# A change to a kernel

A Trainium2 kernel in Tile for eight cores. Each change is traced through the code before it is run; then its result is given, and at the end why.

## The inputs

From the reference program:

~~~python
kernel_name = 'mk_adj_resnorm_d1_adj_r2_5f6a17'
_drawn_inputs = setup_float32
def setup_float32(seed: int=0):
    np.random.seed(seed)
    _w = jnp.asarray
    def _rec_inputs():
        import jax
        import jax.numpy as jnp
        _gk = jax.random.key(0)
        x = -9.806e-05 + 1 * jax.random.normal(jax.random.fold_in(_gk, 1), (2048, 128), jnp.float32)
        _a = jax.random.bernoulli(jax.random.fold_in(_gk, 2), 0.00195312, (2048, 2048))
        _a = jnp.logical_or(_a, jnp.swapaxes(_a, -1, -2))
        _a = jnp.logical_or(_a, jnp.eye(2048, dtype=bool))
        _af = _a.astype(jnp.float32)
        _af = _af * jax.random.uniform(jax.random.fold_in(_gk, 3), (2048, 2048), jnp.float32, 0.05, 1)
        adj = _af
        return (x, adj)
    x, adj = _rec_inputs()
    def _L0_gnn_setup():
        import jax, jax.numpy as jnp
        import numpy as np
        N_NODE = 2048
        N_FEA_IN = 128
        N_FEA_OUT = 128
        key = jax.random.key(0)
        k_x, k_a, k_w, k_att = jax.random.split(key, 4)
        stdv_w = 1.0 / np.sqrt(N_FEA_OUT)
        stdv_a = 1.0 / np.sqrt(2 * N_FEA_OUT)
        X = jax.random.normal(k_x, (N_NODE, N_FEA_IN), dtype=jnp.float32)
        A = jax.random.uniform(k_a, (N_NODE, N_NODE), dtype=jnp.float32)
        W = jax.random.uniform(k_w, (N_FEA_IN, N_FEA_OUT), minval=-stdv_w, maxval=stdv_w, dtype=jnp.float32)
        a = jax.random.uniform(k_att, (1, 2 * N_FEA_OUT), minval=-stdv_a, maxval=stdv_a, dtype=jnp.float32)
        return {'X': X, 'A': A, 'W': W, 'a': a}
    _L0_gnn_all = _L0_gnn_setup()
    _L0_gnn_in = {k: v for k, v in _L0_gnn_all.items() if k in ('W', 'a')}
    del _L0_gnn_all
    return {'x': x, 'adj': adj, 'L0_gnn_W': _L0_gnn_in['W'], 'L0_gnn_a': _L0_gnn_in['a']}
def setup_float32(seed=0):
    import zlib
    import numpy as np
    out = dict(_drawn_inputs(seed))
    spreads = {}
    factors = {}
    for name, (base, spread) in spreads.items():
        noise = np.random.default_rng([zlib.crc32(name.encode()), seed]).standard_normal(out[name].shape)
        drawn = base * np.exp(spread * noise) if base else spread * noise
        out[name] = jnp.asarray(drawn.astype(out[name].dtype))
    for name, factor in factors.items():
        out[name] = (out[name] * factor).astype(out[name].dtype)
    return out
def setup_inputs():
    return {k: jnp.asarray(v).astype(jnp.bfloat16) for k, v in setup_float32(0).items()}
~~~

## The kernel

This version passes the check below.

~~~python
import concourse.bass as bass
from concourse import mybir
from concourse.masks import make_identity
F32 = mybir.dt.float32
BF16 = mybir.dt.bfloat16
ALU = mybir.AluOpType
ACT = mybir.ActivationFunctionType
N, F, P, C = 2048, 128, 128, 8
NT = N // P
R = N // C
GROUP = [list(range(8))]
def input_shard_spec():
    return {"adj": (("core_a", "core_b", "hbm"), None)}
def kernel(tc, ins, outs):
    nc = tc.nc
    x, adj, w, a = ins["x"], ins["adj"], ins["L0_gnn_W"], ins["L0_gnn_a"]
    out = outs[0]
    pid = nc.sync.partition_id()
    with (
        tc.sbuf_pool(name="const", bufs=1) as cp,
        tc.sbuf_pool(name="work", bufs=3) as wp,
        tc.sbuf_pool(name="att", bufs=6) as ap,
        tc.psum_pool(name="pb", bufs=6) as pb,
        tc.psum_pool(name="pT", bufs=1) as pT,
        tc.psum_pool(name="pH", bufs=1) as pH,
    ):
        nc.scalar.preload_act_table_set("natural_log_exp_and_others")
        ident = cp.tile([P, P], BF16, name="ident")
        make_identity(nc, ident[:])
        ones = cp.tile([P, P], BF16, name="ones")
        nc.gpsimd.memset(ones[:], 1.0)
        tiny = cp.tile([P, 1], F32, name="tiny")
        nc.gpsimd.memset(tiny[:], 1.2e-38)
        eps = cp.tile([P, 1], F32, name="eps")
        nc.gpsimd.memset(eps[:], 1e-5)
        w_sb = cp.tile([P, F], BF16, name="w_sb")
        a_sb = cp.tile([P, 2 * F], BF16, name="a_sb")
        x_sb = cp.tile([P, NT, F], BF16, name="x_sb")
        a_rows = [cp.tile([P, N], BF16, name=f"a_rows{h}") for h in range(2)]
        xo = cp.tile([P, 2, F], BF16, name="xo")
        xv = x[:, :].rearrange("(r p h) f -> p r (h f)", p=P, h=2)
        xs = x_sb[:].rearrange("p (r h) f -> p r (h f)", h=2)
        av = adj[:, :].rearrange("(p h) k -> p h k", h=2)
        nc.sync.dma_start(out=xs[:, 0:4, :], in_=xv[:, 0:4, :])
        nc.scalar.dma_start(out=a_sb[:], in_=a[0:1, :].broadcast_to([P, 2 * F]))
        nc.sync.dma_start(out=w_sb[:], in_=w[:, :])
        nc.scalar.dma_start(out=xs[:, 4:8, :], in_=xv[:, 4:8, :])
        nc.sync.dma_start(out=a_rows[0][:, 0:1024], in_=av[:, 0, 0:1024])
        nc.sync.dma_start(out=a_rows[0][:, 1024:2048], in_=av[:, 0, 1024:2048])
        nc.sync.dma_start(out=a_rows[1][:], in_=av[:, 1, :])
        nc.sync.dma_start(out=xo[:], in_=x[bass.ds(pid * R, R), :].rearrange("(p h) f -> p h f", h=2))
        warm = cp.tile([P, 512], BF16, name="warm")
        nc.vector.memset(warm[:], 1.0)
        wa = cp.tile([P, 2], F32, name="wa")
        scr = cp.tile([P, 2, F], F32, name="scr")
        wac_b = cp.tile([P, P], BF16, name="wac_b")
        war_b = cp.tile([P, P], BF16, name="war_b")
        wab = cp.tile([P, 2], BF16, name="wab")
        xT = cp.tile([P, NT, P], BF16, name="xT")
        vb = cp.tile([P, N], BF16, name="vb")
        r1 = cp.tile([P, NT], F32, name="r1")
        wk = cp.tile([P, NT], F32, name="wk")
        vj = cp.tile([P, NT], F32, name="vj")
        s_ps = pT.tile([P, NT, 2], F32, name="T")
        def heat(n):
            dummy = pb.tile([P, 512], F32, name="bank")
            for _ in range(n):
                nc.tensor.matmul(dummy[:], lhsT=warm[:, 0:P], rhs=warm[:], start=True, stop=True)
        def x_flip(q):
            tp = pb.tile([P, 4, P], BF16, name="bank")
            for t in range(4):
                nc.tensor.transpose(tp[:, t, :], x_sb[:, 4 * q + t, :], ident[:])
            return tp
        def x_take(q, tp):
            dst = xT[:, 4 * q:4 * q + 4, :]
            nc.vector.tensor_copy(dst, tp[:])
        def wa_half(i):
            sl = slice(F, 2 * F) if i == 0 else slice(0, F)
            nc.vector.scalar_tensor_tensor(
                out=scr[:, i, :], in0=w_sb[:], scalar=1.0, in1=a_sb[:, sl],
                op0=ALU.mult, op1=ALU.mult, accum_out=wa[:, i:i + 1])
        def s_mm(q):
            for t in range(4 * q, 4 * q + 4):
                nc.tensor.matmul(s_ps[:, t, :], lhsT=xT[:, t, :], rhs=wab[:], start=True, stop=True)
        def v_mm(q):
            vps = pb.tile([P, 512], F32, name="bank")
            nc.tensor.matmul(vps[:], lhsT=wac_b[:], rhs=xT[:, 4 * q:4 * q + 4, :].rearrange("p t f -> p (t f)"), start=True, stop=True)
            nc.scalar.activation(vb[:, 512 * q:512 * q + 512], vps[:], ACT.Exp, scale=0.99)
        def r_exp(sl):
            nc.scalar.activation(r1[:, sl], s_ps[:, sl, 0], ACT.Exp)
            nc.scalar.activation(wk[:, sl], s_ps[:, sl, 0], ACT.Exp, scale=0.01)
        aT = cp.tile([P, 2, NT, P], BF16, name="aT")
        def a_col(h, t):
            r, hh = divmod(t, 2)
            return a_rows[h][:, R * r + hh:R * r + hh + 2 * P - 1:2]
        def load_aT(h, q, eng):
            tp = pb.tile([P, 4, P], BF16, name="bank")
            for t in range(4):
                nc.tensor.transpose(tp[:, t, :], a_col(h, 4 * q + t), ident[:])
            if eng == 0:
                nc.vector.tensor_copy(aT[:, h, 4 * q:4 * q + 4, :], tp[:])
            elif eng == 2:
                nc.vector.tensor_copy(aT[:, h, 4 * q:4 * q + 4, :], tp[:])
            else:
                nc.scalar.copy(aT[:, h, 4 * q:4 * q + 4, :], tp[:])
        g = cp.tile([P, NT, N], BF16, name="g")
        def g_first(q):
            sl = slice(512 * q, 512 * q + 512)
            nc.vector.tensor_scalar(g[:, 0, sl], vb[:, sl], r1[:, 0:1], wk[:, 0:1], op0=ALU.mult, op1=ALU.max)
        xw = cp.tile([P, NT, F], BF16, name="xw")
        def load_xw(q):
            xp = pb.tile([P, 4, F], F32, name="bank")
            for t in range(4):
                nc.tensor.matmul(xp[:, t, :], lhsT=xT[:, 4 * q + t, :], rhs=w_sb[:], start=True, stop=True)
            nc.scalar.copy(xw[:, 4 * q:4 * q + 4, :], xp[:])
        order = tc.manual_schedule(engines={mybir.EngineType.PE})
        order.__enter__()
        with tc.manual_schedule(engines={mybir.EngineType.DVE, mybir.EngineType.Activation}):
            heat(4)
            t0, t1 = x_flip(0), x_flip(1)
            wa_half(1)
            nc.scalar.activation(wac_b[:], ones[:], ACT.Copy, scale=wa[:, 1:2])
            x_take(0, t0)
            x_take(1, t1)
            wa_half(0)
            nc.vector.tensor_copy(wab[:], wa[:])
            v_mm(0)
            v_mm(1)
            t2, t3 = x_flip(2), x_flip(3)
            x_take(2, t2)
            x_take(3, t3)
            s_mm(0)
            r_exp(slice(0, 4))
            load_aT(0, 0, 1)
            g_first(0)
            v_mm(2)
            v_mm(3)
            g_first(1)
            s_mm(1)
            s_mm(2)
            s_mm(3)
            r_exp(slice(4, 16))
            g_first(2)
            g_first(3)
            nc.scalar.activation(vj[:], s_ps[:, :, 1], ACT.Exp, scale=0.99)
            nc.vector.tensor_scalar(war_b[:], ones[:], wa[:, 0:1], None, op0=ALU.mult)
        def own_rows():
            tp = pb.tile([P, 2, P], BF16, name="bank")
            for h in range(2):
                nc.tensor.transpose(tp[:, h, :], xo[:, h, :], ident[:])
            nc.scalar.copy(xoT[:], tp[:])
        def own_exps():
            so = pb.tile([P, 2 + R], F32, name="bank")
            for h in range(2):
                nc.tensor.matmul(so[:, h:h + 1], lhsT=xoT[:, h, :], rhs=wab[:, 0:1], start=True, stop=True)
            nc.tensor.matmul(so[:, 2:2 + R], lhsT=war_b[:], rhs=xoT[:].rearrange("p h f -> p (h f)"), start=True, stop=True)
            nc.scalar.activation(wi[:], so[:, 0:2], ACT.Exp, scale=0.01)
            nc.scalar.activation(ub[:].rearrange("p h f -> p (h f)"), so[:, 2:2 + R], ACT.Exp, scale=0.99)
        xoT = cp.tile([P, 2, P], BF16, name="xoT")
        wi = cp.tile([P, 2], F32, name="wi")
        ub = cp.tile([P, 2, P], BF16, name="ub")
        extra = {(0, 11): lambda: load_aT(0, 1, 1), (1, 0): lambda: load_aT(0, 2, 1), (2, 0): lambda: load_aT(0, 3, 1),
                 (3, 0): own_rows, (4, 0): own_exps}
        for q in range(4):
            extra[(5 + 2 * q, 0)] = lambda q=q: load_aT(1, q, 1)
            extra[(6 + 2 * q, 0)] = lambda q=q: load_xw(q)
        nps0 = [pb.tile([P, 4, P], F32, name="bank") for _ in range(4)]
        for k in range(NT):
            if k > 0:
                nc.vector.tensor_scalar(g[:, k, :], vb[:], r1[:, k:k + 1], wk[:, k:k + 1], op0=ALU.mult, op1=ALU.max)
            for j in range(NT):
                nc.tensor.matmul(nps0[j // 4][:, j % 4, :], lhsT=g[:, k, j * P:(j + 1) * P], rhs=aT[:, 0, k, :],
                                 start=(k == 0 and j % 4 == 0), stop=(k == NT - 1), skip_group_check=True)
                if (k, j) in extra:
                    extra[(k, j)]()
        gt = [cp.tile([P, NT, P], BF16, name=f"gt{h}") for h in range(2)]
        for h in range(2):
            for j in range(NT):
                nc.gpsimd.tensor_scalar(gt[h][:, j, :], ub[:, h, :], vj[:, j:j + 1], 1.0, op0=ALU.mult, op1=ALU.max)
        T_ps = [None, None]
        tm = [None, None]
        def att(h, j0, n, nps):
            sq = wp.tile([P, 4, P], F32, name="sq")[:, 0:n, :]
            nc.scalar.activation(sq, nps, ACT.Square)
            nc.scalar.activation(sq, sq, ACT.Ln, bias=tiny[:])
            e = wp.tile([P, 4, P], BF16, name="e")[:, 0:n, :]
            nc.scalar.activation(e, sq, ACT.Exp, scale=-1.0)
            gn = wp.tile([P, 4, P], BF16, name="gn")[:, 0:n, :]
            nc.vector.tensor_tensor(gn, nps, gt[h][:, j0:j0 + n, :], op=ALU.mult)
            at = ap.tile([P, 4, P], BF16, name="at")
            nc.vector.tensor_tensor(at[:, 0:n, :], gn, e, op=ALU.mult)
            return at
        def add_T(h, j0, n, at):
            for jj in range(n):
                j = j0 + jj
                nc.tensor.matmul(T_ps[h][:], lhsT=at[:, jj, :], rhs=xw[:, j, :], start=(j == 0), stop=(j == NT - 1))
        def num1(j0, n):
            nps = pb.tile([P, 4, P], F32, name="bank")
            for jj in range(n):
                j = j0 + jj
                for k in range(NT):
                    nc.tensor.matmul(nps[:, jj, :], lhsT=g[:, k, j * P:(j + 1) * P], rhs=aT[:, 1, k, :],
                                     start=(k == 0), stop=(k == NT - 1))
            return att(1, j0, n, nps[:, 0:n, :])
        tall = [cp.tile([P, C, F], BF16, name=f"tall{h}") for h in range(2)]
        every = cp.tile([P, C, 2 * F], BF16, name="every")
        with tc.collective(replica_groups=GROUP, shared_outs=[tall[0][:], tall[1][:], every[:]], sems=3) as cc:
            def send_T(h):
                tm[h] = cp.tile([P, F], BF16, name=f"tm{h}")
                nc.vector.tensor_scalar(tm[h][:], T_ps[h][:], wi[:, h:h + 1], None, op0=ALU.mult)
                inc = cc.remote_dma_broadcast_einops(tall[h][:], tm[h][:], remote_sem=cc.sems[h], repeat="R p f -> S p R f")
                cc.wait_inc(cc.sems[h], inc, acquire=[tall[h][:]])
            def add_H(h):
                for m in range(2):
                    if h == 0:
                        nc.tensor.matmul(H[m][:], lhsT=ident[:], rhs=xo[:, m, :], start=True, stop=False, skip_group_check=True)
                    for r in range(C):
                        nc.tensor.matmul(H[m][:], lhsT=aT[:, m, 2 * r + h, :], rhs=tall[h][:, r, :],
                                         start=False, stop=(h == 1 and r == C - 1), skip_group_check=True)
            T_ps[0] = pT.tile([P, F], F32, name="T")
            a0 = [att(0, 4 * q, 4, nps0[q][:]) for q in range(4)]
            b0 = num1(0, 4)
            add_T(0, 0, 4, a0[0])
            add_T(0, 4, 4, a0[1])
            b1 = num1(4, 4)
            add_T(0, 8, 4, a0[2])
            add_T(0, 12, 4, a0[3])
            send_T(0)
            b2 = num1(8, 4)
            T_ps[1] = pT.tile([P, F], F32, name="T")
            add_T(1, 0, 4, b0)
            b3 = num1(12, 2)
            add_T(1, 4, 4, b1)
            b4 = num1(14, 1)
            add_T(1, 8, 4, b2)
            b5 = num1(15, 1)
            add_T(1, 12, 2, b3)
            H = [pH.tile([P, F], F32, name="H"), pb.tile([P, F], F32, name="bank")]
            add_H(0)
            add_T(1, 14, 1, b4)
            add_T(1, 15, 1, b5)
            send_T(1)
            heat(7)
            add_H(1)
            order.__exit__(None, None, None)
            st = cp.tile([P, 2, 6], F32, name="st")
            mv = cp.tile([P, 2, 2], F32, name="mv")
            rs = cp.tile([P, 2], F32, name="rs")
            ob = cp.tile([P, 2, F], BF16, name="ob")
            for h in range(2):
                nc.vector.bn_stats(st[:, h, :], H[h][:])
                nc.vector.bn_aggr(mv[:, h, :], st[:, h, :])
                nc.scalar.activation(rs[:, h:h + 1], mv[:, h, 1:2], ACT.Ln, bias=eps[:])
                nc.scalar.activation(rs[:, h:h + 1], rs[:, h:h + 1], ACT.Exp, scale=-0.5)
                nc.vector.tensor_scalar(ob[:, h, :], H[h][:], mv[:, h, 0:1], rs[:, h:h + 1], op0=ALU.subtract, op1=ALU.mult)
            inc = cc.remote_dma_broadcast_einops(every[:], ob[:].rearrange("p h f -> p (h f)"), remote_sem=cc.sems[2], repeat="R p f -> S p R f")
            cc.wait_inc(cc.sems[2], inc, acquire=[every[:]])
        nc.sync.dma_start(out=out[:, :].rearrange("(r p h) f -> p r (h f)", p=P, h=2), in_=every[:])
~~~

## The check

Each version is built for the chip and then run in the instruction-level simulator with its race detector on. The run must end, and the outputs must be finite and agree with the reference within bounds. A version can fail by a data race, a semaphore race, a deadlock, NaN or inf, wrong values, a read of memory that it has not written, or a refusal by the build. The simulator fills memory that was never written with NaN and refuses most reads of bytes that still belong to an earlier tile. Tile gives a tile its slot at its first write; tiles of one tag take their slots in the order in which the code first writes them, while other ready work may be reordered; a deadlock over slots is found when the kernel is built.

## Change 1, to the kernel above

~~~diff
--- before.py
+++ after.py
@@ -1,28 +1,27 @@
-import concourse.bass as bass
 from concourse import mybir
 from concourse.masks import make_identity
 F32 = mybir.dt.float32
 BF16 = mybir.dt.bfloat16
 ALU = mybir.AluOpType
 ACT = mybir.ActivationFunctionType
+ENG = mybir.EngineType
 N, F, P, C = 2048, 128, 128, 8
 NT = N // P
 R = N // C
+PK = 68
 GROUP = [list(range(8))]
 def input_shard_spec():
-    return {"adj": (("core_a", "core_b", "hbm"), None)}
+    return {"adj": (("core_a", "core_b", "hbm"), None), "x": (("core_a", "core_b", "hbm"), None)}
 def kernel(tc, ins, outs):
     nc = tc.nc
     x, adj, w, a = ins["x"], ins["adj"], ins["L0_gnn_W"], ins["L0_gnn_a"]
     out = outs[0]
-    pid = nc.sync.partition_id()
     with (
         tc.sbuf_pool(name="const", bufs=1) as cp,
         tc.sbuf_pool(name="work", bufs=3) as wp,
         tc.sbuf_pool(name="att", bufs=6) as ap,
-        tc.psum_pool(name="pb", bufs=6) as pb,
+        tc.psum_pool(name="pb", bufs=7) as pb,
         tc.psum_pool(name="pT", bufs=1) as pT,
-        tc.psum_pool(name="pH", bufs=1) as pH,
     ):
         nc.scalar.preload_act_table_set("natural_log_exp_and_others")
         ident = cp.tile([P, P], BF16, name="ident")
@@ -33,152 +32,64 @@
         nc.gpsimd.memset(tiny[:], 1.2e-38)
         eps = cp.tile([P, 1], F32, name="eps")
         nc.gpsimd.memset(eps[:], 1e-5)
+        warm = cp.tile([P, 512], BF16, name="warm")
+        nc.vector.memset(warm[:], 1.0)
+        mine = cp.tile([P, 2, PK], F32, name="mine")
+        nc.vector.memset(mine[:], 0.0)
         w_sb = cp.tile([P, F], BF16, name="w_sb")
         a_sb = cp.tile([P, 2 * F], BF16, name="a_sb")
-        x_sb = cp.tile([P, NT, F], BF16, name="x_sb")
         a_rows = [cp.tile([P, N], BF16, name=f"a_rows{h}") for h in range(2)]
         xo = cp.tile([P, 2, F], BF16, name="xo")
-        xv = x[:, :].rearrange("(r p h) f -> p r (h f)", p=P, h=2)
-        xs = x_sb[:].rearrange("p (r h) f -> p r (h f)", h=2)
         av = adj[:, :].rearrange("(p h) k -> p h k", h=2)
-        nc.sync.dma_start(out=xs[:, 0:4, :], in_=xv[:, 0:4, :])
+        nc.sync.dma_start(out=w_sb[:], in_=w[:, :])
         nc.scalar.dma_start(out=a_sb[:], in_=a[0:1, :].broadcast_to([P, 2 * F]))
-        nc.sync.dma_start(out=w_sb[:], in_=w[:, :])
-        nc.scalar.dma_start(out=xs[:, 4:8, :], in_=xv[:, 4:8, :])
+        nc.sync.dma_start(out=xo[:], in_=x[:, :].rearrange("(p h) f -> p h f", h=2))
         nc.sync.dma_start(out=a_rows[0][:, 0:1024], in_=av[:, 0, 0:1024])
         nc.sync.dma_start(out=a_rows[0][:, 1024:2048], in_=av[:, 0, 1024:2048])
-        nc.sync.dma_start(out=a_rows[1][:], in_=av[:, 1, :])
-        nc.sync.dma_start(out=xo[:], in_=x[bass.ds(pid * R, R), :].rearrange("(p h) f -> p h f", h=2))
-        warm = cp.tile([P, 512], BF16, name="warm")
-        nc.vector.memset(warm[:], 1.0)
+        nc.sync.dma_start(out=a_rows[1][:, 0:1024], in_=av[:, 1, 0:1024])
         wa = cp.tile([P, 2], F32, name="wa")
         scr = cp.tile([P, 2, F], F32, name="scr")
         wac_b = cp.tile([P, P], BF16, name="wac_b")
         war_b = cp.tile([P, P], BF16, name="war_b")
         wab = cp.tile([P, 2], BF16, name="wab")
-        xT = cp.tile([P, NT, P], BF16, name="xT")
-        vb = cp.tile([P, N], BF16, name="vb")
-        r1 = cp.tile([P, NT], F32, name="r1")
-        wk = cp.tile([P, NT], F32, name="wk")
-        vj = cp.tile([P, NT], F32, name="vj")
-        s_ps = pT.tile([P, NT, 2], F32, name="T")
-        def heat(n):
+        xoT = cp.tile([P, 2, P], BF16, name="xoT")
+        gall = cp.tile([P, 2, C, PK], F32, name="gall")
+        wi = cp.tile([P, 2], F32, name="wi")
+        ub = cp.tile([P, 2, P], BF16, name="ub")
+        xwo = cp.tile([P, 2, F], BF16, name="xwo")
+        xw = cp.tile([P, C, 2 * F], BF16, name="xw")
+        aT = cp.tile([P, 2, NT, P], BF16, name="aT")
+        g = cp.tile([P, NT, N], BF16, name="g")
+        gt = [cp.tile([P, NT, P], BF16, name=f"gt{h}") for h in range(2)]
+        tall = [cp.tile([P, C, F], BF16, name=f"tall{h}") for h in range(2)]
+        every = cp.tile([P, C, 2 * F], BF16, name="every")
+        f_all = gall[:].rearrange("p h r c -> p (h r) c")[:, :, 64:67]
+        v_all = gall[:].rearrange("p h r c -> p (h r) c").bitcast(BF16)
+        f_own = mine[:, :, 64:67]
+        v_own = mine[:].bitcast(BF16)
+        def heat(n, width=512):
             dummy = pb.tile([P, 512], F32, name="bank")
             for _ in range(n):
-                nc.tensor.matmul(dummy[:], lhsT=warm[:, 0:P], rhs=warm[:], start=True, stop=True)
-        def x_flip(q):
-            tp = pb.tile([P, 4, P], BF16, name="bank")
-            for t in range(4):
-                nc.tensor.transpose(tp[:, t, :], x_sb[:, 4 * q + t, :], ident[:])
-            return tp
-        def x_take(q, tp):
-            dst = xT[:, 4 * q:4 * q + 4, :]
-            nc.vector.tensor_copy(dst, tp[:])
+                nc.tensor.matmul(dummy[:, 0:width], lhsT=warm[:, 0:P], rhs=warm[:, 0:width], start=True, stop=True)
         def wa_half(i):
             sl = slice(F, 2 * F) if i == 0 else slice(0, F)
             nc.vector.scalar_tensor_tensor(
                 out=scr[:, i, :], in0=w_sb[:], scalar=1.0, in1=a_sb[:, sl],
                 op0=ALU.mult, op1=ALU.mult, accum_out=wa[:, i:i + 1])
-        def s_mm(q):
-            for t in range(4 * q, 4 * q + 4):
-                nc.tensor.matmul(s_ps[:, t, :], lhsT=xT[:, t, :], rhs=wab[:], start=True, stop=True)
-        def v_mm(q):
-            vps = pb.tile([P, 512], F32, name="bank")
-            nc.tensor.matmul(vps[:], lhsT=wac_b[:], rhs=xT[:, 4 * q:4 * q + 4, :].rearrange("p t f -> p (t f)"), start=True, stop=True)
-            nc.scalar.activation(vb[:, 512 * q:512 * q + 512], vps[:], ACT.Exp, scale=0.99)
-        def r_exp(sl):
-            nc.scalar.activation(r1[:, sl], s_ps[:, sl, 0], ACT.Exp)
-            nc.scalar.activation(wk[:, sl], s_ps[:, sl, 0], ACT.Exp, scale=0.01)
-        aT = cp.tile([P, 2, NT, P], BF16, name="aT")
         def a_col(h, t):
-            r, hh = divmod(t, 2)
+            hh, r = divmod(t, C)
             return a_rows[h][:, R * r + hh:R * r + hh + 2 * P - 1:2]
         def load_aT(h, q, eng):
-            tp = pb.tile([P, 4, P], BF16, name="bank")
-            for t in range(4):
-                nc.tensor.transpose(tp[:, t, :], a_col(h, 4 * q + t), ident[:])
-            if eng == 0:
-                nc.vector.tensor_copy(aT[:, h, 4 * q:4 * q + 4, :], tp[:])
-            elif eng == 2:
-                nc.vector.tensor_copy(aT[:, h, 4 * q:4 * q + 4, :], tp[:])
-            else:
-                nc.scalar.copy(aT[:, h, 4 * q:4 * q + 4, :], tp[:])
-        g = cp.tile([P, NT, N], BF16, name="g")
-        def g_first(q):
-            sl = slice(512 * q, 512 * q + 512)
-            nc.vector.tensor_scalar(g[:, 0, sl], vb[:, sl], r1[:, 0:1], wk[:, 0:1], op0=ALU.mult, op1=ALU.max)
-        xw = cp.tile([P, NT, F], BF16, name="xw")
-        def load_xw(q):
-            xp = pb.tile([P, 4, F], F32, name="bank")
-            for t in range(4):
-                nc.tensor.matmul(xp[:, t, :], lhsT=xT[:, 4 * q + t, :], rhs=w_sb[:], start=True, stop=True)
-            nc.scalar.copy(xw[:, 4 * q:4 * q + 4, :], xp[:])
-        order = tc.manual_schedule(engines={mybir.EngineType.PE})
-        order.__enter__()
-        with tc.manual_schedule(engines={mybir.EngineType.DVE, mybir.EngineType.Activation}):
-            heat(4)
-            t0, t1 = x_flip(0), x_flip(1)
-            wa_half(1)
-            nc.scalar.activation(wac_b[:], ones[:], ACT.Copy, scale=wa[:, 1:2])
-            x_take(0, t0)
-            x_take(1, t1)
-            wa_half(0)
-            nc.vector.tensor_copy(wab[:], wa[:])
-            v_mm(0)
-            v_mm(1)
-            t2, t3 = x_flip(2), x_flip(3)
-            x_take(2, t2)
-            x_take(3, t3)
-            s_mm(0)
-            r_exp(slice(0, 4))
-            load_aT(0, 0, 1)
-            g_first(0)
-            v_mm(2)
-            v_mm(3)
-            g_first(1)
-            s_mm(1)
-            s_mm(2)
-            s_mm(3)
-            r_exp(slice(4, 16))
-            g_first(2)
-            g_first(3)
-            nc.scalar.activation(vj[:], s_ps[:, :, 1], ACT.Exp, scale=0.99)
-            nc.vector.tensor_scalar(war_b[:], ones[:], wa[:, 0:1], None, op0=ALU.mult)
-        def own_rows():
-            tp = pb.tile([P, 2, P], BF16, name="bank")
-            for h in range(2):
-                nc.tensor.transpose(tp[:, h, :], xo[:, h, :], ident[:])
-            nc.scalar.copy(xoT[:], tp[:])
-        def own_exps():
-            so = pb.tile([P, 2 + R], F32, name="bank")
-            for h in range(2):
-                nc.tensor.matmul(so[:, h:h + 1], lhsT=xoT[:, h, :], rhs=wab[:, 0:1], start=True, stop=True)
-            nc.tensor.matmul(so[:, 2:2 + R], lhsT=war_b[:], rhs=xoT[:].rearrange("p h f -> p (h f)"), start=True, stop=True)
-            nc.scalar.activation(wi[:], so[:, 0:2], ACT.Exp, scale=0.01)
-            nc.scalar.activation(ub[:].rearrange("p h f -> p (h f)"), so[:, 2:2 + R], ACT.Exp, scale=0.99)
-        xoT = cp.tile([P, 2, P], BF16, name="xoT")
-        wi = cp.tile([P, 2], F32, name="wi")
-        ub = cp.tile([P, 2, P], BF16, name="ub")
-        extra = {(0, 11): lambda: load_aT(0, 1, 1), (1, 0): lambda: load_aT(0, 2, 1), (2, 0): lambda: load_aT(0, 3, 1),
-                 (3, 0): own_rows, (4, 0): own_exps}
-        for q in range(4):
-            extra[(5 + 2 * q, 0)] = lambda q=q: load_aT(1, q, 1)
-            extra[(6 + 2 * q, 0)] = lambda q=q: load_xw(q)
-        nps0 = [pb.tile([P, 4, P], F32, name="bank") for _ in range(4)]
-        for k in range(NT):
-            if k > 0:
-                nc.vector.tensor_scalar(g[:, k, :], vb[:], r1[:, k:k + 1], wk[:, k:k + 1], op0=ALU.mult, op1=ALU.max)
-            for j in range(NT):
-                nc.tensor.matmul(nps0[j // 4][:, j % 4, :], lhsT=g[:, k, j * P:(j + 1) * P], rhs=aT[:, 0, k, :],
-                                 start=(k == 0 and j % 4 == 0), stop=(k == NT - 1), skip_group_check=True)
-                if (k, j) in extra:
-                    extra[(k, j)]()
-        gt = [cp.tile([P, NT, P], BF16, name=f"gt{h}") for h in range(2)]
-        for h in range(2):
-            for j in range(NT):
-                nc.gpsimd.tensor_scalar(gt[h][:, j, :], ub[:, h, :], vj[:, j:j + 1], 1.0, op0=ALU.mult, op1=ALU.max)
-        T_ps = [None, None]
-        tm = [None, None]
+            tp = pb.tile([P, 2, 2, P], BF16, name="bank")
+            r0 = 2 * q
+            for hh in range(2):
+                for r in range(2):
+                    nc.tensor.transpose(tp[:, hh, r, :], a_col(h, C * hh + r0 + r), ident[:])
+            dst = aT[:, h].rearrange("p (hh r) i -> p hh r i", hh=2)[:, :, r0:r0 + 2, :]
+            nc.vector.tensor_copy(dst, tp[:]) if eng == 0 else nc.scalar.copy(dst, tp[:])
+        def g_part(k, lo, hi):
+            nc.vector.tensor_scalar(g[:, k, P * lo:P * hi].rearrange("p (t c) -> p t c", c=P), v_all[:, lo:hi, 0:P],
+                                    f_all[:, k, 0:1], f_all[:, k, 1:2], op0=ALU.mult, op1=ALU.max)
         def att(h, j0, n, nps):
             sq = wp.tile([P, 4, P], F32, name="sq")[:, 0:n, :]
             nc.scalar.activation(sq, nps, ACT.Square)
@@ -190,10 +101,12 @@
             at = ap.tile([P, 4, P], BF16, name="at")
             nc.vector.tensor_tensor(at[:, 0:n, :], gn, e, op=ALU.mult)
             return at
+        T_ps = [None, None]
         def add_T(h, j0, n, at):
             for jj in range(n):
                 j = j0 + jj
-                nc.tensor.matmul(T_ps[h][:], lhsT=at[:, jj, :], rhs=xw[:, j, :], start=(j == 0), stop=(j == NT - 1))
+                hh, r = divmod(j, C)
+                nc.tensor.matmul(T_ps[h][:], lhsT=at[:, jj, :], rhs=xw[:, r, hh * F:hh * F + F], start=(j == 0), stop=(j == NT - 1))
         def num1(j0, n):
             nps = pb.tile([P, 4, P], F32, name="bank")
             for jj in range(n):
@@ -202,20 +115,83 @@
                     nc.tensor.matmul(nps[:, jj, :], lhsT=g[:, k, j * P:(j + 1) * P], rhs=aT[:, 1, k, :],
                                      start=(k == 0), stop=(k == NT - 1))
             return att(1, j0, n, nps[:, 0:n, :])
-        tall = [cp.tile([P, C, F], BF16, name=f"tall{h}") for h in range(2)]
-        every = cp.tile([P, C, 2 * F], BF16, name="every")
-        with tc.collective(replica_groups=GROUP, shared_outs=[tall[0][:], tall[1][:], every[:]], sems=3) as cc:
+        with (
+            tc.collective(replica_groups=GROUP, shared_outs=[gall[:], xw[:], tall[0][:], tall[1][:], every[:]], sems=7) as cc,
+            tc.manual_schedule(engines={ENG.PE}),
+        ):
+            sems = iter(cc.sems)
+            def send(dst, src):
+                sem = next(sems)
+                inc = cc.remote_dma_broadcast_einops(dst, src, remote_sem=sem, repeat="R p f -> S p R f")
+                cc.wait_inc(sem, inc, acquire=[dst])
+            with tc.manual_schedule(engines={ENG.DVE, ENG.Activation}):
+                heat(5)
+                tp = pb.tile([P, 2, P], BF16, name="bank")
+                for h in range(2):
+                    nc.tensor.transpose(tp[:, h, :], xo[:, h, :], ident[:])
+                wa_half(1)
+                nc.scalar.activation(wac_b[:], ones[:], ACT.Copy, scale=wa[:, 1:2])
+                wa_half(0)
+                nc.vector.tensor_copy(wab[:], wa[:])
+                nc.vector.tensor_copy(xoT[:], tp[:])
+                nc.vector.tensor_scalar(war_b[:], ones[:], wa[:, 0:1], None, op0=ALU.mult)
+                heat(1)
+                s_ps = pb.tile([P, 2, 2], F32, name="bank")
+                for h in range(2):
+                    nc.tensor.matmul(s_ps[:, h, :], lhsT=xoT[:, h, :], rhs=wab[:], start=True, stop=True)
+                v_ps = pb.tile([P, 2, P], F32, name="bank")
+                nc.tensor.matmul(v_ps[:].rearrange("p h f -> p (h f)"), lhsT=wac_b[:], rhs=xoT[:].rearrange("p h f -> p (h f)"), start=True, stop=True)
+                nc.scalar.activation(f_own[:, :, 0:1], s_ps[:, :, 0:1], ACT.Exp)
+                nc.scalar.activation(f_own[:, :, 1:2], s_ps[:, :, 0:1], ACT.Exp, scale=0.01)
+                nc.scalar.activation(f_own[:, :, 2:3], s_ps[:, :, 1:2], ACT.Exp, scale=0.99)
+                for h in range(2):
+                    nc.scalar.activation(v_own[:, h, 0:P], v_ps[:, h, :], ACT.Exp, scale=0.99)
+                    send(gall[:, h], mine[:, h, :])
+                nc.scalar.dma_start(out=a_rows[1][:, 1024:2048], in_=av[:, 1, 1024:2048])
+                u_ps = pb.tile([P, 2, P], F32, name="bank")
+                nc.tensor.matmul(u_ps[:].rearrange("p h f -> p (h f)"), lhsT=war_b[:], rhs=xoT[:].rearrange("p h f -> p (h f)"), start=True, stop=True)
+                nc.scalar.activation(ub[:], u_ps[:], ACT.Exp, scale=0.99)
+                nc.scalar.activation(wi[:], s_ps[:, :, 0], ACT.Exp, scale=0.01)
+                load_aT(0, 0, 0)
+                xw_ps = pb.tile([P, 2, F], F32, name="bank")
+                for h in range(2):
+                    nc.tensor.matmul(xw_ps[:, h, :], lhsT=xoT[:, h, :], rhs=w_sb[:], start=True, stop=True)
+                nc.scalar.copy(xwo[:], xw_ps[:])
+                send(xw[:], xwo[:].rearrange("p h f -> p (h f)"))
+                load_aT(0, 1, 0)
+                load_aT(0, 2, 0)
+                load_aT(0, 3, 1)
+                load_aT(1, 0, 1)
+                load_aT(1, 1, 1)
+                for lo in (0, C):
+                    for k in range(2):
+                        g_part(k, lo, lo + C)
+            nps0 = [pb.tile([P, 4, P], F32, name="bank") for _ in range(4)]
+            def num0(k, js):
+                for j in js:
+                    nc.tensor.matmul(nps0[j // 4][:, j % 4, :], lhsT=g[:, k, j * P:(j + 1) * P], rhs=aT[:, 0, k, :],
+                                     start=(k == 0 and j % 4 == 0), stop=(k == NT - 1), skip_group_check=True)
+            for lo in (0, C):
+                for k in range(2):
+                    num0(k, range(lo, lo + C))
+            for k in range(2, NT):
+                g_part(k, 0, NT)
+                num0(k, range(NT))
+                if k in (4, 6):
+                    load_aT(1, k // 2, 1)
+            for h in range(2):
+                for j in range(NT):
+                    nc.gpsimd.tensor_scalar(gt[h][:, j, :], ub[:, h, :], f_all[:, j, 2:3], 1.0, op0=ALU.mult, op1=ALU.max)
             def send_T(h):
-                tm[h] = cp.tile([P, F], BF16, name=f"tm{h}")
-                nc.vector.tensor_scalar(tm[h][:], T_ps[h][:], wi[:, h:h + 1], None, op0=ALU.mult)
-                inc = cc.remote_dma_broadcast_einops(tall[h][:], tm[h][:], remote_sem=cc.sems[h], repeat="R p f -> S p R f")
-                cc.wait_inc(cc.sems[h], inc, acquire=[tall[h][:]])
+                tm = cp.tile([P, F], BF16, name=f"tm{h}")
+                nc.vector.tensor_scalar(tm[:], T_ps[h][:], wi[:, h:h + 1], None, op0=ALU.mult)
+                send(tall[h][:], tm[:])
             def add_H(h):
                 for m in range(2):
                     if h == 0:
                         nc.tensor.matmul(H[m][:], lhsT=ident[:], rhs=xo[:, m, :], start=True, stop=False, skip_group_check=True)
                     for r in range(C):
-                        nc.tensor.matmul(H[m][:], lhsT=aT[:, m, 2 * r + h, :], rhs=tall[h][:, r, :],
+                        nc.tensor.matmul(H[m][:], lhsT=aT[:, m, C * h + r, :], rhs=tall[h][:, r, :],
                                          start=False, stop=(h == 1 and r == C - 1), skip_group_check=True)
             T_ps[0] = pT.tile([P, F], F32, name="T")
             a0 = [att(0, 4 * q, 4, nps0[q][:]) for q in range(4)]
@@ -228,31 +204,32 @@
             send_T(0)
             b2 = num1(8, 4)
             T_ps[1] = pT.tile([P, F], F32, name="T")
+            b3 = num1(12, 2)
+            b4 = num1(14, 1)
+            b5 = num1(15, 1)
             add_T(1, 0, 4, b0)
-            b3 = num1(12, 2)
             add_T(1, 4, 4, b1)
-            b4 = num1(14, 1)
             add_T(1, 8, 4, b2)
-            b5 = num1(15, 1)
             add_T(1, 12, 2, b3)
-            H = [pH.tile([P, F], F32, name="H"), pb.tile([P, F], F32, name="bank")]
-            add_H(0)
             add_T(1, 14, 1, b4)
             add_T(1, 15, 1, b5)
             send_T(1)
-            heat(7)
+            H = [pb.tile([P, F], F32, name="bank") for _ in range(2)]
+            add_H(0)
+            heat(3)
             add_H(1)
-            order.__exit__(None, None, None)
             st = cp.tile([P, 2, 6], F32, name="st")
             mv = cp.tile([P, 2, 2], F32, name="mv")
             rs = cp.tile([P, 2], F32, name="rs")
-            ob = cp.tile([P, 2, F], BF16, name="ob")
+            ob = [cp.tile([P, F], BF16, name=f"ob{h}") for h in range(2)]
+            with tc.manual_schedule(engines={ENG.DVE}):
+                for h in range(2):
+                    nc.vector.bn_stats(st[:, h, :], H[h][:])
+                    nc.vector.bn_aggr(mv[:, h, :], st[:, h, :])
+                    nc.scalar.activation(rs[:, h:h + 1], mv[:, h, 1:2], ACT.Ln, bias=eps[:])
+                    nc.scalar.activation(rs[:, h:h + 1], rs[:, h:h + 1], ACT.Exp, scale=-0.5)
+                for h in range(2):
+                    nc.vector.tensor_scalar(ob[h][:], H[h][:], mv[:, h, 0:1], rs[:, h:h + 1], op0=ALU.subtract, op1=ALU.mult)
             for h in range(2):
-                nc.vector.bn_stats(st[:, h, :], H[h][:])
-                nc.vector.bn_aggr(mv[:, h, :], st[:, h, :])
-                nc.scalar.activation(rs[:, h:h + 1], mv[:, h, 1:2], ACT.Ln, bias=eps[:])
-                nc.scalar.activation(rs[:, h:h + 1], rs[:, h:h + 1], ACT.Exp, scale=-0.5)
-                nc.vector.tensor_scalar(ob[:, h, :], H[h][:], mv[:, h, 0:1], rs[:, h:h + 1], op0=ALU.subtract, op1=ALU.mult)
-            inc = cc.remote_dma_broadcast_einops(every[:], ob[:].rearrange("p h f -> p (h f)"), remote_sem=cc.sems[2], repeat="R p f -> S p R f")
-            cc.wait_inc(cc.sems[2], inc, acquire=[every[:]])
+                send(every[:, :, h * F:h * F + F], ob[h][:])
         nc.sync.dma_start(out=out[:, :].rearrange("(r p h) f -> p r (h f)", p=P, h=2), in_=every[:])
~~~

### Trace

Step 1. The hunks, in order.
- Header: `bass` import dropped, `ENG` and `PK = 68` added, `x` joins `input_shard_spec`, `pid` goes.
- Pools: `pb` 6 to 7 banks, `pH` removed, `pT` stays 1.
- Setup: `mine` [128,2,68] F32 memset; `x_sb`, `xT`, `vb`, `r1`, `wk`, `vj` go; `gall`, `xwo`, new `xw` [P,C,2F] appear with views `f_all`, `v_all`, `f_own`, `v_own`.
- `a_col`, `load_aT`: node-tile index becomes t = hh*8 + r.
- `add_T`, `add_H`: indices follow that layout.
- Collective: opened early, `sems=7`; factor and `xw` sends added; the k loop is split.
- Tail: `add_T(1, ...)` moves after `b5`; `H` comes from `pb`; `ob` is split and sent in two halves.

Step 2. Does the sharded `x` give the same own rows? Before, `xo` came from `x[bass.ds(pid * R, R), :]`. Now each core holds 256 rows under the spec already used for `adj`, and `rearrange("(p h) f -> p h f", h=2)` puts local row 2p+h at partition p, half h. The passing code paired the `adj` shard with `pid * R`, so both slices name one core's rows. No use of `pid` or `bass` remains.

Step 3. The packing of `mine`. A row has 68 words, 272 bytes. `v_own[:, h, 0:P]` covers 128 bf16, words 0 to 63. `f_own` covers words 64, 65, 66. Word 67 would go out unwritten except for `nc.vector.memset(mine[:], 0.0)`. There is no overlap and no hole. For h=0 the send reads words 0..67; the later `v_own` write for h=1 touches words 68..131, so the two do not meet.

Step 4. Do the factors mean what the removed ones meant? `wa_half(0)` gives wa column 0 and `wa_half(1)` column 1, as before. `s_ps[:, h, :]` is `xoT` against `wab`, so column 0 feeds exp(s) and exp(0.01 s), the old `r1` and `wk`; column 1 with 0.99 is the old `vj`. `v_ps` uses `wac_b`, broadcast over partitions, scale 0.99, the old `vb`. `wi` and `ub` use column 0 with 0.01 and 0.99, matching `own_exps`. The values agree.

Step 5. Tile index by hand. `gall` flattens (h r), so t = 8h + r. t=0 is h=0, core 0; t=7 is core 7; t=8 is h=1, core 0; t=15 is h=1, core 7. `a_col(h, 0)` reads columns 0,2,...,254; `a_col(h, 8)` reads 1,3,...,255; `a_col(h, 15)` reads 1793 up to the stop 2048, in bounds. Node 256r+2c+hh agrees with partition c, half hh of core r. In `add_T`, `divmod(j, C)` selects `xw[:, r, hh*F:...]`, and `xwo` half h holds node 2p+h. In `add_H`, `aT[:, m, C * h + r, :]` meets `tall[h][:, r, :]`. All users share one permutation.

Step 6. Is every `aT` tile written? `load_aT(h, q)` fills r = 2q, 2q+1 for both hh, so q=0..3 covers 16 tiles. For h=0 all four calls precede the loop. For h=1, q=0,1 precede it, and `if k in (4, 6)` gives q=2,3. q=2 reads columns 1024..1535, supplied by `nc.scalar.dma_start(out=a_rows[1][:, 1024:2048], ...)`. `num1` follows all of them.

Step 7. Does `g_part` read only received data? For lo=0, k=0 and 1 it reads tiles 0..7 and factors 0 and 1, all in `gall[:, 0]`. For lo=8 it adds `gall[:, 1]`. Each half is acquired through `cc.wait_inc(sem, inc, acquire=[dst])`. k=8..15 read factors of the second half, also acquired. The scalars are F32 [P,1] with one dtype, as the Trainium skill's VectorE page asks of two pointer scalars; v is bf16 SBUF with step 1 inside a tile. The Pool `gt` multiply reads only SBUF.

Step 8. Semaphores. Sends: `gall` 2, `xw` 1, `tall` 2, `every` 2, total 7, and `next(sems)` gives each its own. No wait can be met by another send's increment. `every[:, :, 0:128]` and `[:, :, 128:256]` are disjoint, and the final DMA reads the whole after both acquires. How `remote_dma_broadcast_einops` and the collective's entry are built is not printed; no line here reads or writes a shared output before its send.

Step 9. PSUM slots: 7 + 1 = 8 banks. First writes in `pb`: heat 1, tp 2, heat 3, s_ps 4, v_ps 5, u_ps 6, load 7, xw_ps 8 (slot of 1). Loads 9, 10, 11, 12, 13 take slots that earlier tiles have freed. Is slot 4 freed too? The last read of `s_ps` is the `wi` activation, written before `load_aT(0, 0, 0)` and not dependent on any later PE work. `nps0` takes the slots of tiles 7 to 10, whose readers are copies and one `xwo` copy ahead of `g_part`. Loads 18 and 19 rotate through three further banks. No cycle appears.

Step 10. Accumulation bits. First trips: k=0 j=0 has start and clears bank 0; j=1..3 overwrite under clear bits; j=4 starts bank 1. Then k=1 accumulates in banks 0 and 1 before j=8 starts bank 2. A start clears only its own bank per the Trainium skill's PSUM page, so the split order is harmless. k=7 adds; k=15 stops. `s_ps` and `xw_ps` put two complete matmuls in one bank with nothing accumulating, so a second start loses no data.

Step 11. Do the delayed `add_T(1, ...)` calls strangle the `at` pool? Six buffers: a0 takes 1..4, b0 5, b1 6. b2 needs a0[0]'s slot, b3 a0[1]'s, b4 a0[2]'s, b5 a0[3]'s. All four `add_T(0, ...)` stand on PE before `num1(8, 4)`. b0..b5 are then six live tiles in six slots, exactly full, with no seventh asked for. The tight spot closes. `T_ps[1]` is first written after `b5`; its bank waits for the DVE read in `send_T(0)`.

Step 12. `H` and the tail. Two `pb` tiles plus one heat tile fit in seven once the `num1` banks are evacuated by `att`, whose inputs come earlier. `add_H(0)` opens each bank with the identity matmul; `add_H(1)` only adds. The heat goes to its own bank. The DVE order bn_stats, bn_aggr for both halves, then both `tensor_scalar`, waits on ACT's `rs`, which needs only `mv`.

Step 13. Cross-core deadlock? The sources of the `gall` sends need only local work. DVE waits for the remote data at `g_part`, behind its own copies. The `xwo` copy stands on ACT and needs PE matmuls that do not depend on `gall`. All cores run one order.

Step 14. Weighing. Nothing traced fails. The riskiest new access is `g_part` on the packed `gall`, closed by `acquire=[dst]` per half together with the `mine` memset. What remains open is unseen: the builder's handling of the bitcast view and of sub-range destinations. The forecast is a pass.

Verdict before the run: it passes the check (chance of passing: 84 in 100).

### Result

The version passed the check.

## Why change 1 passed

A near version read memory that it had not written, or went out of bounds:

~~~text
concourse.bass_interp.WorkerFailure: Worker process crashed during simulation: 1 (exit code 1), 3 (exit code 1), 7 (exit code 1), 8 (exit code 1)
Worker 1 raised RuntimeError: Attempt to read data for sbuf tensor mine_140 (id: 22) accessed memory that's partially uninitialized
(The other workers' errors are in this exception's `raised`, and on stderr.)
~~~

From that version to this one:

~~~diff
--- before.py
+++ after.py
@@ -9,5 +9,5 @@
 NT = N // P
 R = N // C
-PK = 136
+PK = 68
 GROUP = [list(range(8))]
 def input_shard_spec():
@@ -35,4 +35,6 @@
         warm = cp.tile([P, 512], BF16, name="warm")
         nc.vector.memset(warm[:], 1.0)
+        mine = cp.tile([P, 2, PK], F32, name="mine")
+        nc.vector.memset(mine[:], 0.0)
         w_sb = cp.tile([P, F], BF16, name="w_sb")
         a_sb = cp.tile([P, 2 * F], BF16, name="a_sb")
@@ -52,6 +54,5 @@
         wab = cp.tile([P, 2], BF16, name="wab")
         xoT = cp.tile([P, 2, P], BF16, name="xoT")
-        mine = cp.tile([P, 2, PK], BF16, name="mine")
-        gall = cp.tile([P, 2, C, PK], BF16, name="gall")
+        gall = cp.tile([P, 2, C, PK], F32, name="gall")
         wi = cp.tile([P, 2], F32, name="wi")
         ub = cp.tile([P, 2, P], BF16, name="ub")
@@ -63,7 +64,8 @@
         tall = [cp.tile([P, C, F], BF16, name=f"tall{h}") for h in range(2)]
         every = cp.tile([P, C, 2 * F], BF16, name="every")
-        v_all = gall[:].rearrange("p h r c -> p (h r) c")
-        f_all = v_all[:, :, P:P + 6].bitcast(F32)
-        f_own = mine[:, :, P:P + 6].bitcast(F32)
+        f_all = gall[:].rearrange("p h r c -> p (h r) c")[:, :, 64:67]
+        v_all = gall[:].rearrange("p h r c -> p (h r) c").bitcast(BF16)
+        f_own = mine[:, :, 64:67]
+        v_own = mine[:].bitcast(BF16)
         def heat(n, width=512):
             dummy = pb.tile([P, 512], F32, name="bank")
@@ -144,5 +146,5 @@
                 nc.scalar.activation(f_own[:, :, 2:3], s_ps[:, :, 1:2], ACT.Exp, scale=0.99)
                 for h in range(2):
-                    nc.scalar.activation(mine[:, h, 0:P], v_ps[:, h, :], ACT.Exp, scale=0.99)
+                    nc.scalar.activation(v_own[:, h, 0:P], v_ps[:, h, :], ACT.Exp, scale=0.99)
                     send(gall[:, h], mine[:, h, :])
                 nc.scalar.dma_start(out=a_rows[1][:, 1024:2048], in_=av[:, 1, 1024:2048])
~~~

The easiest place to break was the packed send `send(gall[:, h], mine[:, h, :])`, which reads a whole row while producers fill only part of it. In the passing version a row is 68 F32 words, 272 bytes: `v_own[:, h, 0:P]` fills words 0 to 63 and `f_own` fills 64 to 66. Word 67 has no producer, and `nc.vector.memset(mine[:], 0.0)` writes it beforehand.

The near version had rows of 136 BF16 elements, also 272 bytes. `mine[:, h, 0:P]` covered elements 0 to 127 and `mine[:, :, P:P + 6].bitcast(F32)` covered 128 to 133. Elements 134 and 135 were written by nothing, and there was no memset. The message names `mine_140` as "partially uninitialized"; it names no instruction, but in the printed code this send is the only reader of `mine`.

The deciding rule comes from the check: a version can fail by a read of memory that it has not written, and a send like this one reads its whole source row. The pad is never used as data, since `g_part` reads `v_all[:, lo:hi, 0:P]` and factors 0 and 1, and `gt` reads factor 2.

Reads of `gall` are held by `acquire=[dst]`: the wait runs no instruction itself, but this core's later accesses of that half wait for the count.

The trace in hindsight. The forecast was right. Step 3 decided it: it counted words 0 to 63 and 64 to 66, saw that word 67 would go out unwritten, and closed that with the memset. The near version's run confirms the same gap. The recount agrees on seven sends for seven semaphores, the tile index at 0, 7, 8 and 15, the bank slots for `nps0`, and six live `at` tiles.

Step 8 left the inside of `remote_dma_broadcast_einops` open, and step 14 the bitcast view and sub-range destinations. The result shows that the builder and simulator take all three as used here; a chip was not run.

To carry over. When several results are packed into one padded row that a single transfer sends whole, add up the elements each producer writes against the row's length, and find who writes the padding before the send.
